# A change to a kernel

A Trainium2 kernel in Tile for eight cores. Each change is traced through the code before it is run; then its result is given, and at the end why.

## The inputs

From the reference program:

~~~python
kernel_name = 'mk_flamingo_gated_d1_seqx_r8_158b79'
~~~

The reference program's inputs, by name, type and shape, before any split over the cores:

~~~text
x: bfloat16 [4, 256, 256]
ctx_512: bfloat16 [4, 256, 64]
g_xattn: bfloat16 [1]
g_ffn: bfloat16 [1]
L0_xattn_W_k: bfloat16 [64, 64]
L0_xattn_b_k: bfloat16 [64]
L0_xattn_ln_gamma: bfloat16 [256]
L0_xattn_ln_beta: bfloat16 [256]
L0_ffn_gate_weight: bfloat16 [16, 256]
L0_ffn_e_score_correction_bias: bfloat16 [16]
L0_ffn_gate_w: bfloat16 [16, 128, 256]
L0_ffn_up_w: bfloat16 [16, 128, 256]
L0_ffn_down_w: bfloat16 [16, 256, 128]
L0_ffn_sh_gate_w: bfloat16 [256, 256]
L0_ffn_sh_up_w: bfloat16 [256, 256]
L0_ffn_sh_down_w: bfloat16 [256, 256]
~~~

## The kernel

This version passes the check below.

~~~python
from concourse import mybir
from concourse.libnrt import PhysicalAddress, get_dma_mask_from_physical, logical_to_physical_core_id
FP32 = mybir.dt.float32
BF16 = mybir.dt.bfloat16
ALU = mybir.AluOpType
ACTF = mybir.ActivationFunctionType
AX = mybir.AxisListType
CORES = ("core_a", "core_b", "hbm")
BIG = 1e30
PAD = -3e38
def input_shard_spec():
    return {
        "x": (("core_a", "core_b"), "hbm", None),
        "ctx_512": (("core_a", "core_b"), None, None),
        "L0_ffn_gate_w": (CORES, None, None),
        "L0_ffn_up_w": (CORES, None, None),
        "L0_ffn_down_w": (CORES, None, None),
        "L0_ffn_sh_gate_w": (("core_b", "hbm"), "core_a"),
        "L0_ffn_sh_up_w": (("core_b", "hbm"), "core_a"),
        "L0_ffn_sh_down_w": (("core_b", "hbm"), "core_a"),
    }
def kernel(tc, ins, outs):
    nc = tc.nc
    out = outs[0].rearrange("b (c p) f -> p (b c) f", p=128)
    with (
        tc.sbuf_pool(name="sb", bufs=1) as sb,
        tc.psum_pool(name="psa", bufs=2) as psa,
        tc.psum_pool(name="psb", bufs=4) as psb,
        tc.psum_pool(name="pso", bufs=1) as pso,
        tc.manual_schedule(),
    ):
        build(tc, nc, ins, out, sb, psa, psb, pso)
def build(tc, nc, ins, out, sb, psa, psb, pso):
    v, s, g, pe, sy = nc.vector, nc.scalar, nc.gpsimd, nc.tensor, nc.sync
    groups = [list(range(8))]
    def T(shape, dt, name):
        return sb.tile(shape, dt, name=name)
    def PA(shape, dt, name):
        return psa.tile(shape, dt, name=name, tag="a")
    def PB(shape, dt, name):
        return psb.tile(shape, dt, name=name, tag="b")
    ctx_sb = T([128, 2, 64], BF16, "ctx_sb")
    x_sb = T([128, 256], BF16, "x_sb")
    wk_sb = T([64, 64], BF16, "wk_sb")
    wsh_in = T([64, 3, 128], BF16, "wsh_in")
    wg_in = T([128, 2, 256], BF16, "wg_in")
    wu_in = T([128, 2, 256], BF16, "wu_in")
    wd_in = T([128, 2, 2, 128], BF16, "wd_in")
    gam = T([64, 256], BF16, "gam")
    bet = T([128, 256], BF16, "bet")
    g2 = T([128, 2], BF16, "g2")
    gw_in = T([16, 256], BF16, "gw_in")
    bias = T([128, 16], BF16, "bias")
    sy.dma_start(out=ctx_sb[:], in_=ins["ctx_512"][0].rearrange("(c p) d -> p c d", p=128))
    sy.dma_start(out=x_sb[:], in_=ins["x"][0])
    g.dma_start(out=wk_sb[:], in_=ins["L0_xattn_W_k"][:, :])
    sy.dma_start(out=wg_in[:], in_=ins["L0_ffn_gate_w"].rearrange("n f h -> f n h"))
    sy.dma_start(out=wu_in[:], in_=ins["L0_ffn_up_w"].rearrange("n f h -> f n h"))
    sy.dma_start(out=wd_in[:], in_=ins["L0_ffn_down_w"].rearrange("n (c p) f -> p n c f", p=128))
    sy.dma_start(out=g2[:, 0:1], in_=ins["g_xattn"][:].partition_broadcast(128))
    sy.dma_start(out=g2[:, 1:2], in_=ins["g_ffn"][:].partition_broadcast(128))
    sy.dma_start(out=bet[:], in_=ins["L0_xattn_ln_beta"][:].partition_broadcast(128))
    sy.dma_start(out=gw_in[:], in_=ins["L0_ffn_gate_weight"][:, :])
    sy.dma_start(out=bias[:], in_=ins["L0_ffn_e_score_correction_bias"][:].partition_broadcast(128))
    s.preload_act_table_set("natural_log_exp_and_others")
    ident = T([128, 128], BF16, "ident")
    ones = T([128, 256], BF16, "ones")
    nmn = T([128, 128], BF16, "nmn")
    mhalf = T([128, 1], FP32, "mhalf")
    near = T([128, 3, 256], BF16, "near")
    far = T([128, 4, 256], BF16, "far")
    gpad = T([128, 10], FP32, "gpad")
    gtop = T([128, 16], FP32, "gtop")
    spad = T([128, 20], FP32, "spad")
    stop = T([128, 16], FP32, "stop")
    v.memset(ident[:], 0.0)
    v.memset(nmn[:], -1.0 / 256)
    v.memset(near[:], 0.0)
    v.memset(far[:], 0.0)
    v.memset(ones[:], 1.0)
    v.memset(mhalf[:], -0.5)
    for t in (gpad, gtop, spad, stop):
        v.memset(t[:], PAD)
    g.affine_select(out=ident[:], in_=ident[:], compare_op=ALU.not_equal, fill=1.0,
                    base=0, pattern=[[-1, 128]], channel_multiplier=1)
    g.dma_start(out=gam[:], in_=ins["L0_xattn_ln_gamma"][:].partition_broadcast(64))
    def load_shared(t):
        name = ("gate", "up", "down")[t]
        g.dma_start(out=wsh_in[:, t, :], in_=ins["L0_ffn_sh_%s_w" % name][:, :])
    load_shared(0)
    load_shared(1)
    ag = [T([128, 8, 256], BF16, "ag%d" % n) for n in range(2)]
    au = [T([128, 8, 256], BF16, "au%d" % n) for n in range(2)]
    ad = [T([128, 8, 256], BF16, "ad%d" % n) for n in range(2)]
    ash = T([128, 3, 8, 64], BF16, "ash")
    pat = "R p f -> S p R f"
    with tc.collective(replica_groups=groups, sems=8,
                       shared_outs=[ag[0][:], ag[1][:], au[0][:], au[1][:], ad[0][:], ad[1][:], ash[:], near[:], far[:]]) as cc1:
        def send(k, dst, src, p=pat):
            cc1.remote_dma_broadcast_einops(dst, src, remote_sem=cc1.sems[k], repeat=p)
        load_shared(2)
        pout = [pso.tile([128, 256], FP32, name="pout%d" % h) for h in range(2)]
        def warm(n):
            for _ in range(n):
                pe.matmul(pout[0][:], ident[:], ones[:], start=True, stop=True)
        pnm = PB([64, 1], FP32, "pnm")
        for c in range(2):
            pe.matmul(pnm[:], ctx_sb[:, c, :], nmn[:, 0:1], start=(c == 0), stop=(c == 1))
        nm = T([64, 1], FP32, "nm")
        v.tensor_copy(nm[:], pnm[:])
        pcT = PB([64, 2, 128], BF16, "pcT")
        for c in range(2):
            pe.transpose(pcT[:, c, :], ctx_sb[:, c, :], ident[:])
        pcc = PB([128, 64], FP32, "pcc")
        for c in range(2):
            pe.matmul(pcc[:], nmn[:], ctx_sb[:, c, :], start=(c == 0), stop=(c == 1))
        cc = T([128, 2, 64], BF16, "cc")
        v.tensor_tensor(cc[:], ctx_sb[:], pcc[:].unsqueeze(1).broadcast_to([128, 2, 64]), ALU.add)
        pA = PA([64, 64], FP32, "pA")
        pe.matmul(pA[:], wk_sb[:], wk_sb[:], start=True, stop=True)
        pxT = PB([128, 2, 128], BF16, "pxT")
        for c in range(2):
            pe.transpose(pxT[:, c, :], x_sb[:, c * 128:(c + 1) * 128], ident[:])
        ccT = T([64, 256], BF16, "ccT")
        s.activation(ccT[:], pcT[:].rearrange("p a b -> p (a b)"), ACTF.Identity, bias=nm[:])
        A = T([64, 64], BF16, "A")
        v.tensor_copy(A[:], pA[:])
        xT = T([128, 2, 128], BF16, "xT")
        v.tensor_copy(xT[:], pxT[:])
        mg = [T([128, 2, 128], BF16, "mg%d" % n) for n in range(2)]
        mu = [T([128, 2, 128], BF16, "mu%d" % n) for n in range(2)]
        pg0 = PA([128, 2, 128], BF16, "pg0")
        for c in range(2):
            pe.transpose(pg0[:, c, :], wg_in[:, 0, c * 128:(c + 1) * 128], ident[:])
        s.copy(mg[0][:], pg0[:])
        send(0, ag[0][:], mg[0][:].rearrange("p a b -> p (a b)"))
        st1 = T([128, 6], FP32, "st1")
        mv1 = T([128, 2], FP32, "mv1")
        cvar = T([128, 1], FP32, "cvar")
        v.bn_stats(st1[:], x_sb[:])
        pD = PB([64, 256], FP32, "pD")
        pe.matmul(pD[:], A[:], ccT[:], start=True, stop=True)
        pT1 = PB([64, 128], FP32, "pT1")
        for c in range(2):
            pe.matmul(pT1[:], cc[:, c, :], xT[:, c, :], start=(c == 0), stop=(c == 1))
        pu0 = PA([128, 2, 128], BF16, "pu0")
        for c in range(2):
            pe.transpose(pu0[:, c, :], wu_in[:, 0, c * 128:(c + 1) * 128], ident[:])
        T1 = T([64, 128], BF16, "T1")
        D = T([64, 256], BF16, "D")
        Dg = T([64, 256], BF16, "Dg")
        s.copy(D[:], pD[:])
        v.bn_aggr(mv1[:], st1[:])
        v.tensor_copy(T1[:], pT1[:])
        v.tensor_scalar(cvar[:], mv1[:, 1:2], 1e-5, 256e-6, ALU.add, ALU.mult)
        v.tensor_tensor(Dg[:], D[:], gam[:], ALU.mult)
        v.tensor_copy(mu[0][:], pu0[:])
        send(0, au[0][:], mu[0][:].rearrange("p a b -> p (a b)"))
        gwT = T([128, 2, 16], BF16, "gwT")
        psim = PB([128, 256], FP32, "psim")
        pe.matmul(psim[:], T1[:], D[:], start=True, stop=True)
        warm(0)
        psg = PB([128, 256], FP32, "psg")
        pe.matmul(psg[:], T1[:], Dg[:], start=True, stop=True)
        pgw = PA([128, 2, 16], BF16, "pgw")
        for c in range(2):
            pe.transpose(pgw[:, c, :], gw_in[:, c * 128:(c + 1) * 128], ident[0:16, 0:16])
        pg1 = PA([128, 4, 128], BF16, "pg1")
        for t, src in enumerate((wg_in, wu_in)):
            for c in range(2):
                pe.transpose(pg1[:, 2 * t + c, :], src[:, 1, c * 128:(c + 1) * 128], ident[:])
        tg = T([128, 2], FP32, "tg")
        eg = T([128, 2], FP32, "eg")
        junk = T([128, 256], BF16, "junk")
        ssq = T([128, 4], FP32, "ssq")
        s.activation(eg[:], g2[:], ACTF.Exp, scale=2.0)
        s.activation(junk[:], psim[:], ACTF.Square, accum_out=ssq[:, 0:1])
        s.activation(ssq[:, 1:2], ssq[:, 0:1], ACTF.Ln, bias=cvar[:], scale=1.0 / 256)
        s.activation(ssq[:, 2:3], ssq[:, 1:2], ACTF.Exp, scale=-0.5)
        s.mul(gwT[:], pgw[:], 0.5)
        s.copy(mg[1][:], pg1[:, 0:2, :])
        s.copy(mu[1][:], pg1[:, 2:4, :])
        warm(2)
        plx = PB([128, 2, 16], FP32, "plx")
        for c in range(2):
            pe.matmul(plx[:, 0, :], xT[:, c, :], gwT[:, c, :], start=(c == 0), stop=(c == 1))
        for c in range(2):
            pe.matmul(plx[:, 1, :], ones[:, 0:128], gwT[:, c, :], start=(c == 0), stop=(c == 1))
        md = T([128, 2, 256], BF16, "md")
        pd = PB([128, 2, 256], BF16, "pd")
        for n in range(2):
            for c in range(2):
                pe.transpose(pd[:, n, c * 128:(c + 1) * 128], wd_in[:, n, c, :], ident[:])
        msf = T([128, 1], FP32, "msf")
        xm = T([128, 256], BF16, "xm")
        k0 = T([128, 2], FP32, "k0")
        gs = T([128, 16], FP32, "gs")
        s.copy(gs[:], plx[:, 1, :])
        v.tensor_scalar(eg[:], eg[:], 1.0, None, ALU.add)
        v.tensor_scalar(k0[:, 0:1], mv1[:, 1:2], 1e-5, None, ALU.add)
        v.reciprocal(tg[:], eg[:])
        v.tensor_scalar(tg[:], tg[:], -2.0, 1.0, ALU.mult, ALU.add)
        tga = tg[:, 0:1]
        v.scalar_tensor_tensor(msf[:], tga, 1.0 / 256, mv1[:, 0:1], ALU.mult, ALU.add)
        g.tensor_scalar(xm[:], x_sb[:], msf[:], None, ALU.subtract)
        send(1, ag[1][:], mg[1][:].rearrange("p a b -> p (a b)"))
        send(7, au[1][:], mu[1][:].rearrange("p a b -> p (a b)"))
        tgs = T([128, 2], FP32, "tgs")
        nl0 = T([128, 2, 16], FP32, "nl0")
        v.tensor_scalar(tgs[:, 0:1], tga, 1.0 / 16, None, ALU.mult)
        v.tensor_tensor(k0[:, 1:2], tga, tga, ALU.mult)
        v.tensor_scalar(tgs[:, 1:2], tga, 1.0 / 128, None, ALU.mult)
        v.scalar_tensor_tensor(k0[:, 0:1], k0[:, 1:2], 1.0 / 65536, k0[:, 0:1], ALU.mult, ALU.add)
        y = T([128, 256], FP32, "y")
        v.scalar_tensor_tensor(y[:], psg[:], ssq[:, 2:3], bet[:], ALU.mult, ALU.add)
        nmax = T([128, 1], FP32, "nmax")
        v.tensor_reduce(nmax[:], y[:], AX.X, ALU.max, negate=True)
        e = T([128, 256], BF16, "e")
        esum = T([128, 1], FP32, "esum")
        s.activation(e[:], y[:], ACTF.Exp, bias=nmax[:], accum_out=esum[:])
        warm(3)
        v.scalar_tensor_tensor(nl0[:, 0, :], gs[:], msf[:], plx[:, 0, :], ALU.mult, ALU.subtract)
        dgt = T([128, 128], BF16, "dgt")
        v.tensor_scalar(dgt[:], ident[:], tga, None, ALU.mult)
        v.tensor_copy(md[:], pd[:])
        junk2 = T([128, 256], BF16, "junk2")
        junk3 = T([128, 256], BF16, "junk3")
        see = T([128, 5], FP32, "see")
        s.activation(junk2[:], e[:], ACTF.Square, scale=tgs[:, 0:1], accum_out=see[:, 0:1])
        s.preload_act_table_set("silu_and_others")
        dgS = T([128, 128], BF16, "dgS")
        g.tensor_scalar(dgS[:], ident[:], esum[:], None, ALU.mult)
        v.scalar_tensor_tensor(junk3[:], e[:], tgs[:, 1:2], xm[:], ALU.mult, ALU.mult, accum_out=see[:, 1:2])
        g.tensor_scalar(nl0[:, 1, :], nl0[:, 0, :], esum[:], None, ALU.mult)
        peT = PB([128, 2, 128], BF16, "peT")
        px2 = [PA([128, 128], FP32, "px2a"), PB([128, 128], FP32, "px2b")]
        for c in range(2):
            pe.matmul(px2[c][:], e[:, c * 128:(c + 1) * 128], dgt[:], start=True, stop=False)
        for c in range(2):
            pe.transpose(peT[:, c, :], e[:, c * 128:(c + 1) * 128], ident[:])
        warm(1)
        for c in range(2):
            pe.matmul(px2[c][:], xm[:, c * 128:(c + 1) * 128], dgS[:], start=False, stop=True)
        eT = T([128, 2, 128], BF16, "eT")
        v.scalar_tensor_tensor(see[:, 3:4], esum[:], k0[:, 0:1], see[:, 1:2], ALU.mult, ALU.add)
        v.tensor_copy(eT[:], peT[:])
        v.scalar_tensor_tensor(see[:, 4:5], see[:, 3:4], esum[:], see[:, 0:1], ALU.mult, ALU.add)
        r = T([128, 1], FP32, "r")
        g.tensor_tensor(r[:], see[:, 4:5], mhalf[:], ALU.pow)
        hT = [T([128, 128], BF16, "hT%d" % c) for c in range(2)]
        for c in range(2):
            v.tensor_copy(hT[c][:], px2[c][:])
        pe_l = PB([128, 16], FP32, "pe_l")
        for c in range(2):
            pe.matmul(pe_l[:], eT[:, c, :], gwT[:, c, :], start=(c == 0), stop=(c == 1))
        warm(0)
        msh = T([128, 3, 64], BF16, "msh")
        psh = PA([128, 3, 64], BF16, "psh")
        for t in range(3):
            pe.transpose(psh[:, t, :], wsh_in[:, t, :], ident[0:64, 0:64])
        lx = T([128, 16], FP32, "lx")
        v.scalar_tensor_tensor(lx[:], pe_l[:], tga, nl0[:, 1, :], ALU.mult, ALU.subtract)
        rs = T([128, 2], FP32, "rs")
        v.reciprocal(rs[:, 0:1], esum[:])
        b2 = T([128, 16], FP32, "b2")
        v.tensor_scalar(b2[:], bias[:], 2.0, 1.0, ALU.mult, ALU.add)
        v.tensor_tensor(rs[:, 1:2], rs[:, 0:1], tga, ALU.mult)
        v.tensor_copy(msh[:], psh[:])
        send(3, ash[:], msh[:], "R p t k -> S p t R k")
        send(2, ad[0][:], md[:, 0, :])
        send(4, ad[1][:], md[:, 1, :])
        th = T([128, 16], FP32, "th")
        s.activation(th[:], lx[:], ACTF.Tanh, scale=r[:])
        shv = ash[:].rearrange("p t (c q) k -> p t c (q k)", c=2)
        guv = [[t[n][:].rearrange("p r (k f) -> p r k f", k=2) for t in (ag, au)] for n in range(2)]
        v.tensor_tensor(spad[:, 0:16], th[:], b2[:], ALU.add)
        sv = spad[:, 0:16].rearrange("p (g k) -> p g k", g=4)
        pairs = T([128, 4, 6], FP32, "pairs")
        v.tensor_tensor(pairs[:, :, 0:4].rearrange("p g (a b) -> p g a b", a=2),
                        sv[:, :, 0:2].unsqueeze(3).broadcast_to([128, 4, 2, 2]),
                        sv[:, :, 2:4].unsqueeze(2).broadcast_to([128, 4, 2, 2]), ALU.add)
        v.tensor_tensor(pairs[:, :, 4:6], sv[:, :, 0:4:2], sv[:, :, 1:4:2], ALU.add)
        v.tensor_scalar(th[:], th[:], 1.0, None, ALU.add)
        v.tensor_reduce(gpad[:, 0:4], pairs[:], AX.X, ALU.max)
        x2 = T([128, 256], FP32, "x2")
        for k, n, ts in ((0, 32, (ag[0], au[0])), (1, 16, (ag[1],)), (7, 16, (au[1],)), (2, 16, (ad[0],)),
                         (3, 16, (ash,)), (4, 16, (ad[1],))):
            cc1.wait_inc(cc1.sems[k], n, acquire=[t[:] for t in ts])
        v.max(gtop[:, 6:14], gpad[:])
        v.match_replace(gpad[:], gtop[:, 0:8], gpad[:], BIG)
        v.scalar_tensor_tensor(sv, gpad[:, 0:4].unsqueeze(2).broadcast_to([128, 4, 4]), BIG, sv,
                               ALU.subtract, ALU.add)
        v.max(stop[:, 4:12], spad[:])
        v.match_replace(spad[:], stop[:, 0:8], spad[:], BIG)
        wr = T([128, 16], BF16, "wr")
        wun = T([128, 16], FP32, "wun")
        wsum = T([128, 2], FP32, "wsum")
        v.scalar_tensor_tensor(wr[:], spad[:, 0:16], BIG, th[:], ALU.is_ge, ALU.mult)
        v.scalar_tensor_tensor(wun[:], spad[:, 0:16], BIG, th[:], ALU.is_ge, ALU.mult, accum_out=wsum[:, 0:1])
        order = [(n, q) for n in range(2) for q in range(2)]
        def column(k, i):
            n, q = order[k]
            return 2 * (4 * q + i) + n
        def spread(k):
            c = column(k, 0)
            return wr[:, c:c + 7:2].unsqueeze(2).broadcast_to([128, 4, 128])
        sls = [T([128, 4, 128], BF16, "sl%d" % k) for k in range(4)]
        acts = [T([128, 4, 128], BF16, "act%d" % k) for k in range(4)]
        ats = [T([128, 4, 128], BF16, "actT%d" % k) for k in range(4)]
        tmp = {k: T([128, 4, 128], BF16, "tmp%d" % k) for k in (0, 2, 3)}
        slsh = T([128, 256], BF16, "slsh")
        acs = T([128, 256], BF16, "acs")
        asT = T([128, 2, 128], BF16, "asT")
        mine = [T([128, 128], BF16, "mine%d" % h) for h in range(2)]
        pus = []
        def multiply(k, t, pool, name):
            n, q = order[k]
            pt = pool([128, 4, 128], FP32, name)
            for c in range(2):
                pe.matmul(pt[:], hT[c][:], guv[n][t][:, 4 * q:4 * q + 4, c, :], start=(c == 0), stop=(c == 1))
            return pt
        def gate(k):
            pt = multiply(k, 0, PA, "pgate")
            s.activation(sls[k][:], pt[:], ACTF.Silu, scale=r[:])
        def up(k):
            pus.append(multiply(k, 1, PB, "pup"))
        def flip(k, left):
            pt = [PA([128, 2, 128], BF16, "pactT"), PB([128, 2, 128], BF16, "pactTb")]
            for i in range(4):
                pe.transpose(pt[i // 2][:, i % 2, :], acts[k][:, i, :], ident[:])
            for i, copy in enumerate((left, s.copy)):
                copy(ats[k][:, 2 * i:2 * i + 2, :], pt[i][:])
        def down(k, part=range(4), halves=range(2)):
            n, q = order[k]
            for i, h in [(i, h) for i in part for h in halves]:
                pe.matmul(pout[h][:, 0:128], ats[k][:, i, :], ad[n][:, 4 * q + i, h * 128:(h + 1) * 128],
                          start=(k == 0 and i == 0), stop=False)
        def weigh(k, count=4):
            for i in range(count):
                c = column(k, i)
                v.scalar_tensor_tensor(acts[k][:, i, :], pus[k][:, i, :], wun[:, c:c + 1], sls[k][:, i, :],
                                       ALU.mult, ALU.mult)
        us = {}
        def up_copy(k):
            us[k] = T([128, 4, 128], BF16, "u%d" % k)
            s.copy(us[k][:], pus[k][:])
        gate(0)
        up(0)
        up_copy(0)
        g.tensor_tensor(tmp[0][:], sls[0][:], us[0][:], ALU.mult)
        gate(1)
        up(1)
        gate(2)
        gate(3)
        up(2)
        up_copy(2)
        up(3)
        for k in (2, 3):
            g.tensor_tensor(tmp[k][:], sls[k][:], spread(k), ALU.mult)
        g.tensor_scalar(x2[:], e[:], rs[:, 1:2], None, ALU.mult)
        g.tensor_tensor(x2[:], x2[:], x_sb[:], ALU.add)
        for i in range(4):
            c = column(0, i)
            v.tensor_scalar(acts[0][:, i, :], tmp[0][:, i, :], wun[:, c:c + 1], None, ALU.mult)
        flip(0, s.copy)
        psgu = PB([128, 2, 256], FP32, "psgu")
        for t in range(2):
            for c in range(2):
                pe.matmul(psgu[:, t, :], hT[c][:], shv[:, t, c, :], start=(c == 0), stop=(c == 1))
        s.activation(slsh[:], psgu[:, 0, :], ACTF.Silu, scale=r[:])
        weigh(1)
        down(0, (0, 1))
        v.tensor_scalar(wsum[:, 0:1], wsum[:, 0:1], 2e-20, 0.4, ALU.add, ALU.mult)
        v.tensor_tensor(acts[2][:], tmp[2][:], us[2][:], ALU.mult)
        flip(1, v.tensor_copy)
        down(0, (2, 3))
        pt2 = PA([128, 4, 128], BF16, "pactT2")
        for i in range(4):
            pe.transpose(pt2[:, i, :], acts[2][:, i, :], ident[:])
        s.copy(ats[2][:], pt2[:])
        v.tensor_tensor(acts[3][:], tmp[3][:], pus[3][:], ALU.mult)
        down(1)
        v.scalar_tensor_tensor(acs[:], psgu[:, 1, :], wsum[:, 0:1], slsh[:], ALU.mult, ALU.mult)
        flip(3, v.tensor_copy)
        down(2, halves=(0,))
        pst = PA([128, 2, 128], BF16, "pst")
        for i in range(2):
            pe.transpose(pst[:, i, :], acs[:, i * 128:(i + 1) * 128], ident[:])
        down(2, halves=(1,))
        v.tensor_copy(asT[:], pst[:])
        v.reciprocal(wsum[:, 1:2], wsum[:, 0:1])
        tgr = T([128, 2], FP32, "tgr")
        v.tensor_tensor(tgr[:, 0:1], tg[:, 1:2], r[:], ALU.mult)
        v.tensor_tensor(tgr[:, 1:2], wsum[:, 1:2], tgr[:, 0:1], ALU.mult)
        for h in range(2):
            down(3, halves=(h,))
            for i in range(2):
                pe.matmul(pout[h][:, 0:128], asT[:, i, :], shv[:, 2, i, h * 128:(h + 1) * 128],
                          start=False, stop=(i == 1))
        for h in range(2):
            v.scalar_tensor_tensor(mine[h][:], pout[h][:, 0:128], tgr[:, 1:2], x2[:, h * 128:(h + 1) * 128],
                                   ALU.mult, ALU.add)
        for h in range(2):
            sy.dma_start(out=out[:, 0, h * 128:(h + 1) * 128], in_=mine[h][:])
        for arm in tc.SwitchCoreId([mybir.EngineType.Pool]):
            rank = arm.logical % 8
            phys = [logical_to_physical_core_id(arm.logical - rank + r, arm.node_id_4, trn_type="TRN2") for r in range(8)]
            masks = [get_dma_mask_from_physical(phys[r], phys[0]) for r in range(8)]
            if rank:
                pa = PhysicalAddress.from_phys(phys[0])
                to = near[:, rank - 1, :] if rank < 4 else far[:, rank - 4, :]
                for h in range(2):
                    cc1.remote_dma(to[:, h * 128:(h + 1) * 128], mine[h][:], remote_sem=cc1.sems[5 + rank // 4],
                                   pid=pa.pnc, routing_id=pa.rid, dma_engine_mask=masks[rank])
            else:
                cnt = [2 * sum(bin(m).count("1") for m in ms) for ms in (masks[1:4], masks[4:])]
                cc1.wait_inc(cc1.sems[5], cnt[0], acquire=[near[:]])
                cc1.wait_inc(cc1.sems[6], cnt[1], acquire=[far[:]])
    sy.dma_start(out=out[:, 1:4, :], in_=near[:])
    sy.dma_start(out=out[:, 4:8, :], in_=far[:])
~~~

## The check

Each version is built for the chip and then run in the instruction-level simulator with its race detector on. The run must end, and the outputs must be finite and agree with the reference within bounds. A version can fail by a data race, a semaphore race, a deadlock, NaN or inf, wrong values, a read of memory that it has not written, or a refusal by the build. The simulator fills memory that was never written with NaN and refuses most reads of bytes that still belong to an earlier tile. Tile gives a tile its slot at its first write; tiles of one tag take their slots in the order in which the code first writes them, while other ready work may be reordered; a deadlock over slots is found when the kernel is built. The race detector takes semaphore waits and drains, with what follows from them, as order. Queue order serves between TensorE's matmuls and transposes, except in the row-tile case below; on another engine it does not order a compute instruction's write after an earlier compute instruction's read, whatever the distance. It also counts as data races, when nothing orders them, two engines on one PSUM bank and 32-partition quadrant, reads included; two matmuls from different row tiles of one tiling mode into one bank and quadrant; and two Pool instructions in which different Q7 cores both read or both write the same 16 partitions, the cores being counted from each operand's start partition. A wait on an engine's compute instruction covers its earlier compute instructions. Most reads of SBUF or PSUM bytes last written under another tensor's name are refused, padding included.

## Change 1, to the kernel above

~~~diff
--- before.py
+++ after.py
@@ -226,10 +226,10 @@
         junk2 = T([128, 256], BF16, "junk2")
         junk3 = T([128, 256], BF16, "junk3")
         see = T([128, 5], FP32, "see")
+        dgS = T([128, 128], BF16, "dgS")
+        s.mul(dgS[:], ident[:], esum[:])
         s.activation(junk2[:], e[:], ACTF.Square, scale=tgs[:, 0:1], accum_out=see[:, 0:1])
         s.preload_act_table_set("silu_and_others")
-        dgS = T([128, 128], BF16, "dgS")
-        g.tensor_scalar(dgS[:], ident[:], esum[:], None, ALU.mult)
         v.scalar_tensor_tensor(junk3[:], e[:], tgs[:, 1:2], xm[:], ALU.mult, ALU.mult, accum_out=see[:, 1:2])
         g.tensor_scalar(nl0[:, 1, :], nl0[:, 0, :], esum[:], None, ALU.mult)
         peT = PB([128, 2, 128], BF16, "peT")
@@ -242,22 +242,42 @@
         for c in range(2):
             pe.matmul(px2[c][:], xm[:, c * 128:(c + 1) * 128], dgS[:], start=False, stop=True)
         eT = T([128, 2, 128], BF16, "eT")
+        hT = [T([128, 128], BF16, "hT%d" % c) for c in range(2)]
         v.scalar_tensor_tensor(see[:, 3:4], esum[:], k0[:, 0:1], see[:, 1:2], ALU.mult, ALU.add)
-        v.tensor_copy(eT[:], peT[:])
+        v.tensor_copy(hT[0][:], px2[0][:])
         v.scalar_tensor_tensor(see[:, 4:5], see[:, 3:4], esum[:], see[:, 0:1], ALU.mult, ALU.add)
         r = T([128, 1], FP32, "r")
         g.tensor_tensor(r[:], see[:, 4:5], mhalf[:], ALU.pow)
-        hT = [T([128, 128], BF16, "hT%d" % c) for c in range(2)]
-        for c in range(2):
-            v.tensor_copy(hT[c][:], px2[c][:])
-        pe_l = PB([128, 16], FP32, "pe_l")
-        for c in range(2):
-            pe.matmul(pe_l[:], eT[:, c, :], gwT[:, c, :], start=(c == 0), stop=(c == 1))
-        warm(0)
+        v.tensor_copy(eT[:], peT[:])
+        v.tensor_copy(hT[1][:], px2[1][:])
         msh = T([128, 3, 64], BF16, "msh")
-        psh = PA([128, 3, 64], BF16, "psh")
+        psh = PB([128, 3, 64], BF16, "psh")
         for t in range(3):
             pe.transpose(psh[:, t, :], wsh_in[:, t, :], ident[0:64, 0:64])
+        guv = [[t[n][:].rearrange("p r (k f) -> p r k f", k=2) for t in (ag, au)] for n in range(2)]
+        order = [(n, q) for n in range(2) for q in range(2)]
+        pus, pgs = {}, {}
+        def project(dst, name, pool, t, k, cs=range(2)):
+            n, q = order[k]
+            if k not in dst:
+                dst[k] = pool([128, 4, 128], FP32, name)
+            for c in cs:
+                pe.matmul(dst[k][:], hT[c][:], guv[n][t][:, 4 * q:4 * q + 4, c, :], start=(c == 0), stop=(c == 1))
+        def gate(k, cs=range(2)):
+            project(pgs, "pgate", PA, 0, k, cs)
+        def up(k, cs=range(2)):
+            project(pus, "pup", PB, 1, k, cs)
+        pe_l = PB([128, 16], FP32, "pe_l")
+        gate(0, (0,))
+        up(0, (0,))
+        for c in range(2):
+            pe.matmul(pe_l[:], eT[:, c, :], gwT[:, c, :], start=(c == 0), stop=(c == 1))
+        gate(1, (0,))
+        for k in range(2):
+            gate(k, (1,))
+            if k == 0:
+                up(0, (1,))
+        up(1)
         lx = T([128, 16], FP32, "lx")
         v.scalar_tensor_tensor(lx[:], pe_l[:], tga, nl0[:, 1, :], ALU.mult, ALU.subtract)
         rs = T([128, 2], FP32, "rs")
@@ -272,7 +292,6 @@
         th = T([128, 16], FP32, "th")
         s.activation(th[:], lx[:], ACTF.Tanh, scale=r[:])
         shv = ash[:].rearrange("p t (c q) k -> p t c (q k)", c=2)
-        guv = [[t[n][:].rearrange("p r (k f) -> p r k f", k=2) for t in (ag, au)] for n in range(2)]
         v.tensor_tensor(spad[:, 0:16], th[:], b2[:], ALU.add)
         sv = spad[:, 0:16].rearrange("p (g k) -> p g k", g=4)
         pairs = T([128, 4, 6], FP32, "pairs")
@@ -297,7 +316,6 @@
         wsum = T([128, 2], FP32, "wsum")
         v.scalar_tensor_tensor(wr[:], spad[:, 0:16], BIG, th[:], ALU.is_ge, ALU.mult)
         v.scalar_tensor_tensor(wun[:], spad[:, 0:16], BIG, th[:], ALU.is_ge, ALU.mult, accum_out=wsum[:, 0:1])
-        order = [(n, q) for n in range(2) for q in range(2)]
         def column(k, i):
             n, q = order[k]
             return 2 * (4 * q + i) + n
@@ -312,31 +330,20 @@
         acs = T([128, 256], BF16, "acs")
         asT = T([128, 2, 128], BF16, "asT")
         mine = [T([128, 128], BF16, "mine%d" % h) for h in range(2)]
-        pus = []
-        def multiply(k, t, pool, name):
-            n, q = order[k]
-            pt = pool([128, 4, 128], FP32, name)
-            for c in range(2):
-                pe.matmul(pt[:], hT[c][:], guv[n][t][:, 4 * q:4 * q + 4, c, :], start=(c == 0), stop=(c == 1))
-            return pt
-        def gate(k):
-            pt = multiply(k, 0, PA, "pgate")
-            s.activation(sls[k][:], pt[:], ACTF.Silu, scale=r[:])
-        def up(k):
-            pus.append(multiply(k, 1, PB, "pup"))
-        def flip(k, left):
-            pt = [PA([128, 2, 128], BF16, "pactT"), PB([128, 2, 128], BF16, "pactTb")]
-            for i in range(4):
-                pe.transpose(pt[i // 2][:, i % 2, :], acts[k][:, i, :], ident[:])
-            for i, copy in enumerate((left, s.copy)):
-                copy(ats[k][:, 2 * i:2 * i + 2, :], pt[i][:])
+        def silu(k):
+            s.activation(sls[k][:], pgs[k][:], ACTF.Silu, scale=r[:])
+        def flip(k, a, pool, copy, n=2):
+            pt = pool([128, n, 128], BF16, "pactT")
+            for i in range(n):
+                pe.transpose(pt[:, i, :], acts[k][:, a + i, :], ident[:])
+            copy(ats[k][:, a:a + n, :], pt[:])
         def down(k, part=range(4), halves=range(2)):
             n, q = order[k]
             for i, h in [(i, h) for i in part for h in halves]:
                 pe.matmul(pout[h][:, 0:128], ats[k][:, i, :], ad[n][:, 4 * q + i, h * 128:(h + 1) * 128],
                           start=(k == 0 and i == 0), stop=False)
-        def weigh(k, count=4):
-            for i in range(count):
+        def weigh(k, part=range(4)):
+            for i in part:
                 c = column(k, i)
                 v.scalar_tensor_tensor(acts[k][:, i, :], pus[k][:, i, :], wun[:, c:c + 1], sls[k][:, i, :],
                                        ALU.mult, ALU.mult)
@@ -344,46 +351,46 @@
         def up_copy(k):
             us[k] = T([128, 4, 128], BF16, "u%d" % k)
             s.copy(us[k][:], pus[k][:])
-        gate(0)
-        up(0)
+        silu(0)
         up_copy(0)
         g.tensor_tensor(tmp[0][:], sls[0][:], us[0][:], ALU.mult)
-        gate(1)
-        up(1)
+        silu(1)
         gate(2)
+        up(2)
+        silu(2)
         gate(3)
-        up(2)
+        silu(3)
         up_copy(2)
         up(3)
         for k in (2, 3):
             g.tensor_tensor(tmp[k][:], sls[k][:], spread(k), ALU.mult)
         g.tensor_scalar(x2[:], e[:], rs[:, 1:2], None, ALU.mult)
         g.tensor_tensor(x2[:], x2[:], x_sb[:], ALU.add)
-        for i in range(4):
-            c = column(0, i)
-            v.tensor_scalar(acts[0][:, i, :], tmp[0][:, i, :], wun[:, c:c + 1], None, ALU.mult)
-        flip(0, s.copy)
         psgu = PB([128, 2, 256], FP32, "psgu")
         for t in range(2):
             for c in range(2):
                 pe.matmul(psgu[:, t, :], hT[c][:], shv[:, t, c, :], start=(c == 0), stop=(c == 1))
+        for i in range(4):
+            c = column(0, i)
+            v.tensor_scalar(acts[0][:, i, :], tmp[0][:, i, :], wun[:, c:c + 1], None, ALU.mult)
+        flip(0, 0, PA, s.copy)
+        flip(0, 2, PA, s.copy)
+        weigh(1, (0, 1))
+        flip(1, 0, PA, s.copy)
         s.activation(slsh[:], psgu[:, 0, :], ACTF.Silu, scale=r[:])
-        weigh(1)
-        down(0, (0, 1))
+        down(0)
+        weigh(1, (2, 3))
         v.tensor_scalar(wsum[:, 0:1], wsum[:, 0:1], 2e-20, 0.4, ALU.add, ALU.mult)
+        flip(1, 2, PA, s.copy)
         v.tensor_tensor(acts[2][:], tmp[2][:], us[2][:], ALU.mult)
-        flip(1, v.tensor_copy)
-        down(0, (2, 3))
-        pt2 = PA([128, 4, 128], BF16, "pactT2")
-        for i in range(4):
-            pe.transpose(pt2[:, i, :], acts[2][:, i, :], ident[:])
-        s.copy(ats[2][:], pt2[:])
+        flip(2, 0, PB, s.copy, 4)
         v.tensor_tensor(acts[3][:], tmp[3][:], pus[3][:], ALU.mult)
         down(1)
         v.scalar_tensor_tensor(acs[:], psgu[:, 1, :], wsum[:, 0:1], slsh[:], ALU.mult, ALU.mult)
-        flip(3, v.tensor_copy)
+        flip(3, 0, PA, v.tensor_copy)
+        flip(3, 2, PA, s.copy)
         down(2, halves=(0,))
-        pst = PA([128, 2, 128], BF16, "pst")
+        pst = PB([128, 2, 128], BF16, "pst")
         for i in range(2):
             pe.transpose(pst[:, i, :], acs[:, i * 128:(i + 1) * 128], ident[:])
         down(2, halves=(1,))
~~~

### Trace

1. Hunks in order.
 - Hunk 1: `dgS` moves from `g.tensor_scalar` to `s.mul(dgS[:], ident[:], esum[:])`, before the Square activation.
 - Hunk 2: `hT` copies are split around `eT`; `psh` moves from tag "a" to tag "b"; `guv`, `order`, `project`, `gate` and `up` are defined here; `pgate` 0 and 1 (tag "a") and `pup` 0 and 1 (tag "b") are now multiplied here, around `pe_l`.
 - Hunks 3 and 4: the later definitions of `guv` and `order` go.
 - Hunk 5: `multiply`, `gate`, `up` and `flip` are replaced; `silu` is new; `weigh` takes a range.
 - Hunk 6: the main sequence uses `silu(0)`, `silu(1)`, then gates and ups 2 and 3; flips, `psgu` and `pst` change places or tags.

2. `s.mul(dgS[:], ident[:], esum[:])`. `esum` is [128, 1] FP32, written by the Exp activation's `accum_out` on the same engine. Is a [128, 1] operand legal there? The Trainium skill's ScalarE page says that scale may be a per-partition [128, 1] pointer operand, and both operands are in SBUF. That page's sister on VectorE warns that an accumulator output used as the next op's scale is read stale without a semaphore; Tile tracks the write of `esum` and emits that wait. `dgS` is written before the matmuls `xm ... dgS`. It closes on the tracked read-after-write.

3. Copies of `px2` and `peT`. `hT` is created before its first copy. `px2[0]` is read after its stop matmul with `dgS`; `peT` is read after both transposes. The three copies touch three different banks. `r` on Pool reads `see[:, 4:5]`, still written just before it. No order is lost here.

4. Accumulation groups. The PE order is: gate 0 c=0, up 0 c=0, `pe_l` c=0 and 1, gate 1 c=0, gate 0 c=1, up 0 c=1, gate 1 c=1, up 1 c=0 and 1. Each `start=(c == 0)` clears has_written over its own bank. Does an interleaved start wipe another open group? Each tile is [128, 4, 128] FP32, 4*128*4 = 2048 bytes, one whole bank, and `pe_l` is padded to a bank of its own. So the clears fall on different banks, and every group gets its c=0 before its c=1.

5. Slots of tag "a" (2). First writes: ..., pgw, pg1, px2a, pgate0, pgate1, pgate2, pgate3, then pactT tiles. pgate0 takes pgw's successor slot once pg1's readers `s.copy(mg[1])` and `s.copy(mu[1])` are done; pgate1 takes px2a's, freed by `v.tensor_copy(hT[0][:], px2[0][:])`, which also precedes every gate. pgate2 needs `silu(0)`, pgate3 needs `silu(1)`; both stand in the code before them. The Silus read `r` and the gates, neither of which waits on gate 2.

6. Slots of tag "b" (4). First writes: ..., plx, pd, px2b, peT, psh, pup0, pe_l, pup1, pup2, pup3, psgu, pactT of 2, pst. The last readers that free slots are: for plx the `nl0` op, for pd the `md` copy, for px2b `hT[1]`, for peT `eT`, for psh `msh`, for pup0 `up_copy(0)`, for pe_l `lx`, for pup1 `weigh(1, (2, 3))`, for pup2 `up_copy(2)`. Each of these releasing readers is written before the first write of the tile four places further on, so no cycle shows.

7. Who writes the bytes that the moved gates read? `gate(0, (0,))` runs `pe.matmul(dst[k][:], hT[c][:], guv[n][t][:, 4 * q:4 * q + 4, c, :], ...)` with n=0, t=0, q=0: it reads `ag[0]`, ranks 0 to 3. `up(0, (0,))` reads `au[0]` ranks 0 to 3. `gate(1, ...)` and `up(1)` read ranks 4 to 7. Those bytes come only from `send(0, ag[0][:], ...)` and `send(0, au[0][:], ...)`, with `repeat` "R p f -> S p R f": each of the eight cores sends its own shard to every core. Seven of the eight slabs on a core are written by other cores, counted on `cc1.sems[0]`.

8. Where is that count waited for? The line is `cc1.wait_inc(cc1.sems[k], n, acquire=[t[:] for t in ts])`, with first entry `(0, 32, (ag[0], au[0]))`. No hunk moves it; it stands after `x2 = T([128, 256], FP32, "x2")`, below `v.tensor_reduce(gpad[:, 0:4], ...)`. The old `gate(0)` and `up(0)` stood further down, after it. The new calls stand above `lx`, hence before the wait in the code.

9. Can another line order the early reads after the peers' writes? The `hT` inputs depend on this core's own `px2`, `xm`, `e`: no collective data. PE's earlier instructions read local inputs and PSUM slots. A local send's own completion says nothing of a peer's write into this core. The sends `send(1)` and `send(7)` on this core give no count of arrivals either. Waiting for the sixteen-step increments on sems[0] occurs only in the loop of step 8. Dependencies go by trace order, so the later acquire can order itself after these reads, not before them.

10. Could the build move the matmuls below the acquire? Reads traced before an acquire are an earlier access; the acquire acts as a later write of `ag[0]` and `au[0]`, which the reads precede. Nothing printed reverses that. Whether the bytes have in fact landed in a given run is a matter of timing: the sends leave early, so values may even be right, but no wait guarantees it.

11. The remaining places. Gates 2 and 3, `up(2)`, `up(3)`, `psgu` and `down` stay after the wait loop and read acquired buffers. `flip(2, 0, PB, s.copy, 4)` writes [128, 4, 128] BF16, 1024 bytes, in one bank. `down(0)` now follows both flips of 0, and `down(2)` follows the copy of four. `weigh(1, (0, 1))` precedes `flip(1, 0, ...)`, and (2, 3) precedes `flip(1, 2, ...)`. No further fault shows.

12. Weighing: the eight early matmuls on `ag[0]` and `au[0]` read bytes that peers' remote DMAs write, and the only wait for those writes comes later. That is unordered on every schedule; a read of unfilled bytes is possible only if the data is late. The forecast is a data race between TensorE's reads and the incoming DMA writes.

Verdict before the run: it fails with a data race (chance of passing: 4 in 100).

### Result

The version failed with a data race.

~~~text
concourse.bass_interp.WorkerRaceCondition: Worker process crashed during simulation: 1 (exit code 1), 4 (exit code 1), 5 (exit code 1), 6 (exit code 1), 7 (exit code 1), 8 (exit code 1)
Worker 1 raised bass_rust.RaceCondition: Multi-core race on ag0_158: prior op issued by core 0, current op issued by core 0 (detected on core 0)
READ(ag0_158) without proper synchronization with prior op WRITE(ag0_158) that updates collective_0_88 to 2, but this READ only waited on collective_0_88 >= 0.
Prior Instruction I-203 :  PL RemoteDMABroadcastHostgenTriggerAnt wait:S[monotonic_255]>=R[Pool_monotonic_255_cnt] out=[dt.bfloat16@ag0_158_set:[[2048, 128], [1, 2048]]] in=[dt.bfloat16@mg0_195_set:[[256, 128], [1, 256]]] contiguous_bytes=512 remote_sem=101 remote_sem_name=collective_0_88 local_sem_update=SyncUpdate(sync_type='semaphore', id=130, ant_name='DMAHOSTGEN1_88', update_mode='sem-add-imm', update_value=16, update_reg=None) src_stride_d=0 src_stride_i=262144 src_stride_j=0 dst_stride_s=512 dst_stride_i=262144 dst_stride_j=0 dim_i=128 dim_j=1 dst_shared=False cce=0 cce_dtype=0 replica_ [cut]
Current Instruction I-332 :  PE Matmult wait:S[DMAHOSTGEN1_88]>=16 out=[dt.float32@pgate_331_set:[[512, 128], [1, 512]]] in=[dt.bfloat16@ag0_158_set:[[2048, 128], [256, 4], [1, 128]], dt.bfloat16@hT0_316_set:[[128, 128], [1, 128]]] start_tensor_calc=True stop_tensor_calc=False tile_size=(128, 128) tile_position=(0, 0) ldweights=False  layer=timed_kernel
Prior Instruction Traceback:
File "kernel.py", line 32, in kernel
build(tc, nc, ins, out, sb, psa, psb, pso)
File "kernel.py", line 136, in build
send(0, ag[0][:], mg[0][:].rearrange("p a b -> p (a b)"))
File "kernel.py", line 100, in send
cc1.remote_dma_broadcast_einops(dst, src, remote_sem=cc1.sems[k], repeat=p)
~~~

## Trying a fix

Steps 7 to 9 hold this fault: Matmult I-332 is `gate(0, (0,))` reading `ag[0]` against `send(0, ag[0][:], ...)` (I-203). It waits for 16 on DMAHOSTGEN1_88, the local send semaphore, but for 0 on collective_0_88. The acquire of 32 must precede that gate.

~~~diff
--- before.py
+++ after.py
@@ -269,4 +269,5 @@
             project(pus, "pup", PB, 1, k, cs)
         pe_l = PB([128, 16], FP32, "pe_l")
+        cc1.wait_inc(cc1.sems[0], 32, acquire=[ag[0][:], au[0][:]])
         gate(0, (0,))
         up(0, (0,))
@@ -303,5 +304,5 @@
         v.tensor_reduce(gpad[:, 0:4], pairs[:], AX.X, ALU.max)
         x2 = T([128, 256], FP32, "x2")
-        for k, n, ts in ((0, 32, (ag[0], au[0])), (1, 16, (ag[1],)), (7, 16, (au[1],)), (2, 16, (ad[0],)),
+        for k, n, ts in ((1, 16, (ag[1],)), (7, 16, (au[1],)), (2, 16, (ad[0],)),
                          (3, 16, (ash,)), (4, 16, (ad[1],))):
             cc1.wait_inc(cc1.sems[k], n, acquire=[t[:] for t in ts])
~~~

Both sends on `cc1.sems[0]` stand earlier and give 16 each, so 32 covers `ag[0]` and `au[0]` before every early matmul. The declaration holds no engine. `pe_l`, `lx` and the sends behind `msh` now follow TensorE's wait, but the awaited sends come earlier on every core, so no cycle forms. Removing the loop entry keeps the count from being announced twice. The slot orders of tags "a" and "b" close; an unseen fault in the later rearrangement remains the main risk. Chance of passing: 87 in 100.

The patched version passed the check.

The run confirms that the moved projections of pairs 0 and 1 pass once they stand behind the acquire, and that the rest of the rearrangement passes with it; the patched version was not run on a chip. The patch cures the fault and keeps the early projections. It gives up an overlap: `pe_l` follows two of the held matmuls on TensorE, so the router's product now waits for the peers' slabs too.

## Why change 1 failed

By default a `wait_inc` executes nothing: it makes this core's later reads and writes of the acquired buffers wait for the count. A read that stands above it gets no such wait. In the first kernel `gate(0)` and `up(0)` stood below the loop of `wait_inc` calls, and that place protected them.

On a chip the harm is real: nothing holds the matmuls until the peers' slabs land, and the Trainium skill's DMA page says that only the full count means that all data has landed. The gates could multiply stale bytes.

The trace in hindsight. The forecast was right, by the right cause. Step 8 decided it, and step 9 excluded other orders.

Step 5, "takes pgw's successor slot": `px2a` succeeds `pgw`. `pgate0` takes the slot of `pg1`, whose readers the step names rightly. Step 9, "sixteen-step increments on sems[0]": each sender adds 2 per broadcast, which makes 16 per broadcast and 32 in all. The same step has PE's earlier instructions read "PSUM slots"; TensorE cannot read PSUM, it only writes there.

What steps 9 and 10 say of the acquire comes to this: the `wait_inc` declares a count, which holds later accesses and leaves earlier ones alone. The pair that the message names is core 0's own push, while step 7 stressed the seven peers; the missing wait is the same. Step 4 and the eight early matmuls of step 12 recount correctly, and the patched version's pass bears out that the slots of steps 5 and 6 close.

To carry over. When matmuls or other accesses of collective outputs are moved earlier, check that each stands after the `wait_inc` that acquires its buffer; a wait on the local send's semaphore does not stand in for the count of arrivals, even for this core's own push.
